# A change to a kernel

A Trainium2 kernel in raw Bass. Each change is traced through the code before it is run; then its result is given, and at the end why.

## The inputs

From the reference program:

~~~python
kernel_name = 'mk_flamingo_gated_d1_seqx_r4_15c073'
~~~

The reference program's inputs, by name, type and shape:

~~~text
x: float32 [4, 1024, 256]
ctx_1024: float32 [4, 77, 256]
fside_1xSxS2_0: float32 [1, 1024, 77]
g_xattn: float32 [1]
g_ffn: float32 [1]
L0_xattn_W1: float32 [256, 256]
L0_xattn_b1: float32 [256]
L0_xattn_W2: float32 [256, 256]
L0_xattn_b2: float32 [256]
L0_ffn_router_w: float32 [256, 8]
L0_ffn_router_b: float32 [8]
L0_ffn_w1: float32 [8, 256, 2048]
L0_ffn_w2: float32 [8, 1024, 256]
~~~

## The kernel

This version passes the check below. Parts that the changes do not touch are left out, as marked.

~~~python
from contextlib import ExitStack
import concourse.bass as bass
from concourse import mybir
FP32 = mybir.dt.float32
FP32R = mybir.dt.float32r
I32 = mybir.dt.int32
ALU = mybir.AluOpType
ACT = mybir.ActivationFunctionType
AX = mybir.AxisListType
P = 128
def flamingo_block(nc, x, ctx_kv, mask, g_xattn, g_ffn, w1, b1, w2, b2, router_w, router_b, e_w1, e_w2, out):
    B, S, D = x.shape
    KEYS = ctx_kv.shape[1]
    E, _, F2 = e_w1.shape
    F = F2 // 2
    DC = D // P
    NG = S // P
    N = B * S
    NT = N // P
    KB = B * KEYS
    EPS = 1e-5
    SCALE = float(D) ** -0.5
    ROW = D + 2
    MIN_TILES = 3
    PIECES = 3
    PW = F2
    EW = PIECES * PW
    MAXT = NT + MIN_TILES * (E - 1)
    COLS = MAXT + 2
    HALF = 512
    HC = HALF // P
    HOT = 8
    RES = 4
    XR = 4
    assert DC == 2 and F == 2 * HALF and (F // P) * D == PW and D * F2 == DC * P * PW
    x_groups = x.rearrange("b (s p) d -> s p b d", p=P)
    mask_groups = mask.rearrange("a (s p) k -> p (a s) k", p=P)
    out_rows = out.rearrange("b s d -> (b s) d")
    rows = nc.dram_tensor("residual_rows", (N, ROW), FP32).ap()
    rows_groups = rows.rearrange("(b s p) c -> s p b c", b=B, p=P)
    e_w1_pieces = e_w1.rearrange("e (k p) n -> (e k) p n", p=P)
    e_w2_pieces = e_w2.rearrange("e (c p) n -> e p c n", p=P)
    with ExitStack() as top:
        def buffers(stack, make):
            return lambda name, shape, dt=FP32: stack.enter_context(make(name, shape, dt))
        sb = buffers(top, nc.sbuf_tensor)
        def sem(name):
            return top.enter_context(nc.semaphore(name))
# ... lines 49 to 53 left out
        tanh_g = sb("tanh_g", [P, 2])
        idx_gather = sb("idx_gather", [P, COLS], I32)
        idx_scatter = sb("idx_scatter", [P, COLS], I32)
        gate_sorted = sb("gate_sorted", [P, COLS])
        tables = sb("tables", [4, P], I32)
# ... lines 59 to 109 left out
        before = sbr("before", [P, P])
# ... lines 111 to 146 left out
        ps2 = buffers(part2, nc.psum_tensor)
        idx_now = sb2("idx_now", [P, 2], I32)
        x_sorted = sb2("x_sorted", [P, ROW])
        x_norm = sb2("x_norm", [P, D])
        residual = sb2("residual", [P, RES * D])
        xt_hi = sb2("xt_hi", [P, DC, P], FP32R)
        xt_lo = sb2("xt_lo", [P, DC, P], FP32R)
        silu = sb2("silu", [P, 2, HALF])
        hidden = sb2("hidden", [P, 2, HALF])
        ht_hi = sb2("ht_hi", [P, 2, HALF], FP32R)
        ht_lo = sb2("ht_lo", [P, 2, HALF], FP32R)
        out_tile = sb2("out_tile", [P, D])
        pa = [ps2(f"pa{j}", [P, HALF]) for j in range(2)]
        pg = [ps2(f"pg{j}", [P, HALF]) for j in range(2)]
        ph = [ps2(f"ph{j}", [P, HALF]) for j in range(2)]
        py = ps2("py", [P, HALF])
        px = ps2("px", [P, HALF])
        part2.close()
        proj_loaded = sem("proj_loaded")
        misc_loaded = sem("misc_loaded")
        x_loaded = [sem(f"x_loaded{i}") for i in range(XR)]
        rows_stored = [sem(f"rows_stored{i}") for i in range(2)]
        piece_loaded = sem("piece_loaded")
        consts_ready = sem("consts_ready")
        tanh_ready = sem("tanh_ready")
        prep_pe = sem("prep_pe")
        prep_sb = sem("prep_sb")
        prep_dve = sem("prep_dve")
        bn1_ready = sem("bn1_ready")
        mv1_ready = sem("mv1_ready")
        pool_step = sem("pool_step")
        rstd1_ready = sem("rstd1_ready")
        mt_ready = sem("mt_ready")
        bias_ready = sem("bias_ready")
        tab_ready = sem("tab_ready")
        tab_psum = sem("tab_psum")
        rstd2_ready = sem("rstd2_ready")
        mask_c_ready = sem("mask_c_ready")
        xt1_psum = sem("xt1_psum")
        xt1_ready = sem("xt1_ready")
        scores_psum = sem("scores_psum")
        masked_ready = sem("masked_ready")
        max_ready = sem("max_ready")
        probs_ready = sem("probs_ready")
        pt_psum = sem("pt_psum")
        pt_ready = sem("pt_ready")
        inv_ready = sem("inv_ready")
        attn_psum = sem("attn_psum")
        x1_ready = sem("x1_ready")
        bn2_ready = sem("bn2_ready")
        mv2_ready = sem("mv2_ready")
        x1t_psum = sem("x1t_psum")
        x1t_ready = sem("x1t_ready")
        logits_psum = sem("logits_psum")
        logits_ready = sem("logits_ready")
        route_step = sem("route_step")
        route_pool = sem("route_pool")
        centered = sem("centered")
        gate_exp = sem("gate_exp")
        onehot_ready = sem("onehot_ready")
        ranks_psum = sem("ranks_psum")
        pos_ready = sem("pos_ready")
        gate_ready = sem("gate_ready")
        act_distance = sem("act_distance")
        act_slot_hot = sem("act_slot_hot")
        pool_slot_hot = sem("pool_slot_hot")
        tile_hot_ready = sem("tile_hot_ready")
        lists_step = sem("lists_step")
        lists_ready = sem("lists_ready")
        tables_ready = sem("tables_ready")
        w_hi_ready = sem("w_hi_ready")
        w_ready = sem("w_ready")
        idx_now_ready = sem("idx_now_ready")
        gathered = sem("gathered")
        res_ready = sem("res_ready")
        xnorm_ready = sem("xnorm_ready")
        xt_psum = sem("xt_psum")
        xhi_ready = sem("xhi_ready")
        xlo_ready = sem("xlo_ready")
        up_psum = [sem(f"up_psum{j}") for j in range(2)]
        silu_ready = [sem(f"silu_ready{j}") for j in range(2)]
        hidden_ready = [sem(f"hidden_ready{j}") for j in range(2)]
        ht_psum = [sem(f"ht_psum{j}") for j in range(2)]
        hhi_ready = [sem(f"hhi_ready{j}") for j in range(2)]
        hlo_ready = [sem(f"hlo_ready{j}") for j in range(2)]
        down_psum = [sem(f"down_psum{j}") for j in range(2)]
        out_ready = sem("out_ready")
        scattered = sem("scattered")
        NB = NT // HOT
        W_CHUNK = PW // 2
        QUARTERS = 4
        QW = PW // QUARTERS
        N_CHUNK = PIECES * PW // W_CHUNK
        block = top.enter_context(nc.Block())
        @block.sync
        def _(sp):
            sp.dma_start(ctx_in[:], ctx_kv.rearrange("b k d -> k b d")).then_inc(proj_loaded, 16)
            sp.dma_start(w1_in[:], w1.rearrange("(c p) d -> p c d", p=P)).then_inc(proj_loaded, 16)
            sp.dma_start(w2_in[:], w2.rearrange("(c p) d -> p c d", p=P)).then_inc(proj_loaded, 16)
            with nc.allow_non_contiguous_dma(reason="small vectors"):
                sp.dma_start(b1_in[:], b1.rearrange("(c p) -> p c", p=P)).then_inc(proj_loaded, 16)
                sp.dma_start(b2_in[:], b2.rearrange("(c p) -> p c", p=P)).then_inc(proj_loaded, 16)
            sp.dma_start(x_in[:, 0], x_groups[0]).then_inc(x_loaded[0], 16)
            sp.dma_start(gates_in[:, 0:1], g_xattn.partition_broadcast(P)).then_inc(misc_loaded, 16)
            sp.dma_start(gates_in[:, 1:2], g_ffn.partition_broadcast(P)).then_inc(misc_loaded, 16)
            sp.dma_start(mask_in[:], mask_groups).then_inc(misc_loaded, 16)
            sp.dma_start(router_in[:], router_w.rearrange("(c p) e -> p c e", p=P)).then_inc(misc_loaded, 16)
            sp.dma_start(router_b_all[:], router_b.partition_broadcast(P)).then_inc(misc_loaded, 16)
            for g in range(1, XR):
                sp.dma_start(x_in[:, g], x_groups[g]).then_inc(x_loaded[g], 16)
            for k in range(DC):
                if k:
                    sp.wait_ge(piece_loaded, 16 * k)
                sp.dma_start(staging[:, k * PW:(k + 1) * PW], e_w1_pieces[k]).then_inc(piece_loaded, 16)
            sp.wait_ge(piece_loaded, 16 * DC)
            sp.dma_start(staging[:, DC * PW:EW].rearrange("p (c n) -> p c n", n=D), e_w2_pieces[0]).then_inc(piece_loaded, 16)
            for g in range(NG):
                if g + XR < NG:
                    sp.wait_ge(x1_ready, 2 * (g + 1))
                    sp.dma_start(x_in[:, g % XR], x_groups[g + XR]).then_inc(x_loaded[g % XR], 16)
                sp.wait_ge(rstd2_ready, g + 1)
                sp.dma_start(rows_groups[g], x_row[:, g % 2]).then_inc(rows_stored[g % 2], 16)
            for p in range(PIECES, E * PIECES):
                e, k = divmod(p, PIECES)
                sp.wait_ge(w_ready, p + 1 - PIECES)
                sp.wait_ge(piece_loaded, 16 * p)
                at = staging[:, k * PW:(k + 1) * PW]
                if k < DC:
                    sp.dma_start(at, e_w1_pieces[e * DC + k]).then_inc(piece_loaded, 16)
                else:
                    sp.dma_start(at.rearrange("p (c n) -> p c n", n=D), e_w2_pieces[e]).then_inc(piece_loaded, 16)
        @block.gpsimd
        def _(pool):
            step = [0]
            def link(instruction):
                step[0] += 1
                instruction.then_inc(pool_step, 1)
                pool.wait_ge(pool_step, step[0])
            link(nc.gpsimd.memset(ident[:], 0.0))
            nc.gpsimd.affine_select(out=ident[:], in_=ident[:], compare_op=ALU.not_equal, fill=1.0, base=0,
                                    pattern=[[-1, P]], channel_multiplier=1).then_inc(consts_ready, 1)
            nc.gpsimd.memset(mean_of[:], 1.0 / D)
            nc.gpsimd.memset(minus_half[:], -0.5).then_inc(consts_ready, 1)
            def norm1(g):
                r = g % 2
                pool.wait_ge(mv1_ready, g + 1)
                if g >= 2:
                    pool.wait_ge(masked_ready, g - 1)
                link(nc.gpsimd.tensor_scalar(var_eps[:, 0, r], mv1[:, r, :, 1], EPS, None, ALU.add))
                nc.gpsimd.tensor_tensor(out=rstd1[:, r], in0=var_eps[:, 0, r], in1=minus_half[:],
                                        op=ALU.pow).then_inc(rstd1_ready, 1)
            def mask1(g):
                if g == 0:
                    pool.wait_ge(misc_loaded, 80)
                    pool.wait_ge(bias_ready, 1)
                if g >= 2:
                    pool.wait_ge(masked_ready, g - 1)
                nc.gpsimd.tensor_tensor(out=mask_c[:, g % 2], in0=bias_c[:].rearrange("p (b k) -> p b k", b=B),
                                        in1=mask_in[:, g:g + 1, :].to_broadcast([P, B, KEYS]),
                                        op=ALU.add).then_inc(mask_c_ready, 1)
            def norm2(g):
                r = g % 2
                pool.wait_ge(mv2_ready, g + 1)
                link(nc.gpsimd.tensor_scalar(var_eps[:, 1, r], mv2[:, r, :, 1], EPS, None, ALU.add))
                link(nc.gpsimd.tensor_tensor(out=rstd2[:, g], in0=var_eps[:, 1, r], in1=minus_half[:], op=ALU.pow))
                nc.gpsimd.tensor_copy(x_row[:, r, :, D + 1], rstd2[:, g])
                nc.gpsimd.tensor_tensor(out=x_row[:, r, :, D], in0=mv2[:, r, :, 0], in1=rstd2[:, g],
                                        op=ALU.mult).then_inc(rstd2_ready, 1)
            def low0(c):
                pool.wait_ge(w_hi_ready, c + 1)
                at = slice(c * W_CHUNK, (c + 1) * W_CHUNK)
                lo = nc.gpsimd.tensor_tensor(out=w_lo[:, at], in0=staging[:, at], in1=w_hi[:, at].bitcast(FP32),
                                             op=ALU.subtract)
                if c % 2:
                    lo.then_inc(w_ready, 1)
            norm1(0)
            for i in range(1, NG + 2):
                if i - 1 < NG:
                    mask1(i - 1)
                if i < NG:
                    norm1(i)
                if 0 <= i - 2 < NG:
                    norm2(i - 2)
                if 0 <= i - 2 < N_CHUNK:
                    low0(i - 2)
            rstep = [0]
            def rlink(instruction):
                rstep[0] += 1
                instruction.then_inc(route_pool, 1)
                pool.wait_ge(route_pool, rstep[0])
            rlink(nc.gpsimd.memset(before[:], 1.0))
            nc.gpsimd.affine_select(out=before[:], in_=before[:], compare_op=ALU.is_gt, fill=0.0, base=0,
                                    pattern=[[1, P]], channel_multiplier=-1)
            nc.gpsimd.memset(ones[:], 1.0)
            nc.gpsimd.memset(ones_wide[:], 1.0)
            nc.gpsimd.iota(part_iota[:], [[0, 1]], base=0, channel_multiplier=1, allow_small_or_imprecise_dtypes=True)
            nc.gpsimd.iota(slot_iota[:], [[1, P]], base=0, channel_multiplier=0, allow_small_or_imprecise_dtypes=True)
            nc.gpsimd.iota(expert_m8[:], [[1, E]], base=-E, channel_multiplier=0, allow_small_or_imprecise_dtypes=True)
            nc.gpsimd.iota(token_mN[:].rearrange("p (g b) -> p g b", b=B), [[P, NG], [S, B]], base=-N,
                           channel_multiplier=1, allow_small_or_imprecise_dtypes=True)
            nc.gpsimd.iota(col_of_tile[:], [[1, COLS]], base=0, channel_multiplier=0,
                           allow_small_or_imprecise_dtypes=True).then_inc(consts_ready, 1)
            pool.wait_ge(pos_ready, 1)
            pool.wait_ge(consts_ready, 3)
            for t in range((NB - 1) * HOT, NT):
                last = nc.gpsimd.tensor_scalar(slot_hot[:, t], slot_iota[:], pos_f[:, 1, t:t + 1], None, ALU.is_equal)
            last.then_inc(pool_slot_hot, 1)
            pool.wait_ge(lists_ready, 2)
            pool.wait_ge(tables_ready, 1)
            for i in range(2):
                pool.wait_ge(rows_stored[i], 16 * (NG // 2))
            last_tile = pool.value_load(last_sorted[:, 0:1], min_val=E * MIN_TILES - 1, max_val=MAXT - 1)
            total = pool.snap(last_tile + 1)
            def last_row(t):
                return N - 1 if isinstance(t, int) else pool.snap((t >> 6) + (N - 1))
            def gather(t, now):
                nc.gpsimd.tensor_copy(idx_now[:, 0:1], idx_gather[:, bass.ds(t, 1)]).then_inc(idx_now_ready, 1)
                pool.wait_ge(idx_now_ready, now + 1)
                pool.indirect_dma_start(x_sorted[:], None, rows, bass.IndirectOffsetOnAxis(ap=idx_now[:, 0:1], axis=0),
                                        bounds_check=last_row(t), oob_is_err=False).then_inc(gathered, 16)
            def scatter(t, now):
                pool.wait_ge(out_ready, t + 2)
                nc.gpsimd.tensor_copy(idx_now[:, 1:2], idx_scatter[:, bass.ds(t, 1)]).then_inc(idx_now_ready, 1)
                pool.wait_ge(idx_now_ready, now + 1)
                pool.indirect_dma_start(out_rows, bass.IndirectOffsetOnAxis(ap=idx_now[:, 1:2], axis=0), out_tile[:],
                                        None, bounds_check=last_row(t), oob_is_err=False).then_inc(scattered, 16)
            def low_part(t):
                piece = pool.value_load(tile_piece[:, bass.ds(t, 1)], min_val=0, max_val=E * PIECES - 1)
                with pool.If(piece > 0):
                    src = pool.snap((piece % PIECES) * PW)
                    dst = pool.snap(((piece // PIECES) & 1) * EW + src)
                    pool.wait_ge(w_hi_ready, piece + (N_CHUNK - PIECES + 1))
                    for q in range(QUARTERS):
                        lo = nc.gpsimd.tensor_tensor(out=w_lo[:, bass.ds(dst + q * QW, QW)],
                                                     in0=staging[:, bass.ds(src + q * QW, QW)],
                                                     in1=w_hi[:, bass.ds(dst + q * QW, QW)].bitcast(FP32),
                                                     op=ALU.subtract)
                    lo.then_inc(w_ready, 1)
            for t in range(3):
                if t:
                    pool.wait_ge(xnorm_ready, t)
                    pool.wait_ge(res_ready, t)
                gather(t, t)
            low_part(0)
            with pool.Fori(1, total) as t:
                pool.wait_ge(xnorm_ready, t + 2)
                pool.wait_ge(res_ready, t + 2)
                gather(t + 2, t * 2 + 1)
                scatter(t - 1, t * 2 + 2)
                low_part(t)
            scatter(last_tile, total * 2 + 1)
            pool.wait_ge(gathered, total * 16 + 32)
            pool.wait_ge(scattered, total * 16)
        @block.scalar
        def _(act):
            act.wait_ge(misc_loaded, 80)
            nc.scalar.activation(tanh_g[:], gates_in[:], ACT.Tanh).then_inc(tanh_ready, 1)
            act.wait_ge(prep_pe, 1)
            nc.scalar.copy(w2_t[:], ps_q[0][:].rearrange("p (c d) -> p c d", c=DC)).then_inc(prep_sb, 1)
            act.wait_ge(prep_pe, 2)
            nc.scalar.copy(ctx_t[:, 0], ps_x[0][:, 0:KB]).then_inc(prep_sb, 1)
            act.wait_ge(prep_pe, 4)
            nc.scalar.copy(m_t[:], ps_p[:].rearrange("p (c d) -> p c d", c=DC)).then_inc(mt_ready, 1)
            act.wait_ge(prep_pe, 6)
            act.wait_ge(prep_dve, 4)
            nc.scalar.activation(kp_t[:, 0], ps_q[0][:, 0:KB], ACT.Identity, bias=bq[:, 0:1]).then_inc(prep_sb, 1)
            act.wait_ge(prep_pe, 8)
            nc.scalar.mul(keys_t[:, 0], ps_x[0][:, 0:KB], SCALE).then_inc(prep_sb, 1)
            def high0(c):
                if c % 2 == 0:
                    act.wait_ge(piece_loaded, 16 * (c // 2 + 1))
                at = slice(c * W_CHUNK, (c + 1) * W_CHUNK)
                nc.scalar.copy(w_hi[:, at], staging[:, at]).then_inc(w_hi_ready, 1)
            def copy_xt(g):
                act.wait_ge(xt1_psum, g + 1)
                if g:
                    act.wait_ge(scores_psum, g)
                for k in range(DC):
                    last = nc.scalar.copy(x_t[:, k], ps_q[k][:])
                last.then_inc(xt1_ready, 1)
            def copy_pt(g):
                act.wait_ge(pt_psum, g + 1)
                if g:
                    act.wait_ge(attn_psum, 2 * g)
                nc.scalar.copy(probs_t[:], ps_p[0:KEYS, :]).then_inc(pt_ready, 1)
            def copy_x1t(g):
                act.wait_ge(x1t_psum, g + 1)
                if g:
                    act.wait_ge(logits_psum, g)
                for k in range(DC):
                    last = nc.scalar.copy(x1_t[:, k], ps_x[k][:])
                last.then_inc(x1t_ready, 1)
            def softmax(g):
                r = g % 2
                act.wait_ge(max_ready, g + 1)
                if g >= 2:
                    act.wait_ge(pt_psum, g - 1)
                    act.wait_ge(inv_ready, g - 1)
                for b in range(B):
                    last = nc.scalar.activation(probs[:, r, b], masked[:, b], ACT.Exp, bias=neg_max[:, r, b:b + 1],
                                                accum_out=prob_sum[:, r, b:b + 1])
                last.then_inc(probs_ready, 1)
            for i in range(1, NG + 3):
                if i - 1 < NG:
                    copy_xt(i - 1)
                if 0 <= i - 2 < NG:
                    copy_pt(i - 2)
                if 0 <= i - 3 < NG:
                    copy_x1t(i - 3)
                if i - 1 < NG:
                    softmax(i - 1)
                if i - 1 < N_CHUNK:
                    high0(i - 1)
            act.wait_ge(centered, 1)
            nc.scalar.activation(work_b[:], work_b[:], ACT.Exp).then_inc(gate_exp, 1)
            act.wait_ge(pos_ready, 1)
            act.wait_ge(consts_ready, 3)
            for n in range(1, NB - 1):
                for t in range(n * HOT, (n + 1) * HOT):
                    last = nc.scalar.activation(slot_hot[:, t], slot_iota[:], ACT.Abs, bias=pos_f[:, 1, t:t + 1], scale=-1.0)
                last.then_inc(act_distance, 1)
                act.wait_ge(act_distance, n)
                batch = slot_hot[:, n * HOT:(n + 1) * HOT]
                nc.scalar.activation(batch, batch, ACT.Relu, bias=ones[:, 0:1], scale=-1.0).then_inc(act_slot_hot, 1)
            act.wait_ge(tab_psum, 1)
            nc.scalar.copy(tables[:], ps_l[0:4, 0:P]).then_inc(tables_ready, 1)
            act.wait_ge(tables_ready, 1)
            last_tile = act.value_load(last_sorted[:, 0:1], min_val=E * MIN_TILES - 1, max_val=MAXT - 1)
            total = act.snap(last_tile + 1)
            def x_high(t):
                act.wait_ge(xt_psum, t + 1)
                nc.scalar.copy(xt_hi[:], px[:, 0:D].rearrange("p (k n) -> p k n", k=DC)).then_inc(xhi_ready, 1)
            def residual_copy(t):
                act.wait_ge(gathered, t * 16 + 16)
                act.wait_ge(gathered, t * 16 + 16)
                nc.scalar.copy(residual[:, bass.ds((t & (RES - 1)) * D, D)], x_sorted[:, 0:D]).then_inc(res_ready, 1)
            def gate_half(t, j, start):
                act.wait_ge(up_psum[j], t + 1)
                if not start:
                    act.wait_ge(hidden_ready[j], t)
                nc.scalar.activation(silu[:, j], pa[j][:], ACT.Silu).then_inc(silu_ready[j], 1)
            def h_high(t, j, start):
                act.wait_ge(ht_psum[j], t + 1)
                if not start:
                    act.wait_ge(down_psum[j], t + j)
                nc.scalar.copy(ht_hi[:, j], ph[j][:]).then_inc(hhi_ready[j], 1)
            residual_copy(0)
            x_high(0)
            def tile(t, start):
                gate_half(t, 0, start)
                residual_copy(t + 1)
                act.wait_ge(up_psum[1], t + 1)
                x_high(t + 1)
                gate_half(t, 1, start)
                piece = act.value_load(tile_piece[:, bass.ds(t, 1)], min_val=0, max_val=E * PIECES - 1)
                first = act.value_load(tile_first[:, bass.ds(t, 1)], min_val=0, max_val=MAXT)
                h_high(t, 0, start)
                with act.If(piece > 0):
                    slot = ((piece // PIECES) & 1) * EW
                    src = (piece % PIECES) * PW
                    act.wait_ge(down_psum[1], first + 1)
                    act.wait_ge(piece_loaded, (piece + 1) * 16)
                    act.wait_ge(piece_loaded, (piece + 1) * 16)
                    nc.scalar.copy(w_hi[:, bass.ds(slot + src, PW)], staging[:, bass.ds(src, PW)]).then_inc(w_hi_ready, 1)
                h_high(t, 1, start)
            tile(0, True)
            with act.Fori(1, total) as t:
                tile(t, False)
        @block.vector
        def _(dve):
            dve.wait_ge(proj_loaded, 80)
            nc.vector.tensor_reduce(w1_mean[:, 0], w1_in[:], AX.X, ALU.add).then_inc(prep_dve, 1)
            dve.wait_ge(prep_dve, 1)
            nc.vector.tensor_scalar(w1_mean[:, 1], w1_mean[:, 0], 1.0 / D, None, ALU.mult).then_inc(prep_dve, 1)
            dve.wait_ge(prep_dve, 2)
            nc.vector.tensor_tensor(out=w1_c[:], in0=w1_in[:], in1=w1_mean[:, 1].unsqueeze(2).to_broadcast([P, DC, D]),
                                    op=ALU.subtract).then_inc(prep_dve, 1)
            dve.wait_ge(prep_pe, 2)
            nc.vector.tensor_copy(ctx_t[:, 1], ps_x[1][:, 0:KB]).then_inc(prep_sb, 1)
            dve.wait_ge(tanh_ready, 1)
            nc.vector.tensor_scalar(values[:], ctx_in[:], tanh_g[0:KEYS, 0:1], None, ALU.mult)
            dve.wait_ge(prep_pe, 3)
            nc.vector.tensor_tensor(out=router_c[:], in0=router_in[:],
                                    in1=ps_o[:, 1, 0:E].unsqueeze(1).to_broadcast([P, DC, E]), op=ALU.subtract)
            dve.wait_ge(prep_pe, 4)
            nc.vector.tensor_tensor(out=bq[:], in0=ps_l[:, 0:DC], in1=b2_in[:], op=ALU.add).then_inc(prep_dve, 1)
            dve.wait_ge(prep_dve, 4)
            nc.vector.tensor_copy(bq_wide[:], bq[:].unsqueeze(2).to_broadcast([P, DC, P])).then_inc(prep_dve, 1)
            dve.wait_ge(prep_pe, 5)
            nc.vector.tensor_copy(m_c[:], ps_s[:].rearrange("p (c d) -> p c d", c=DC)).then_inc(prep_sb, 1)
            dve.wait_ge(prep_pe, 6)
            nc.vector.tensor_scalar(kp_t[:, 1], ps_q[1][:, 0:KB], bq[:, 1:2], None, ALU.add).then_inc(prep_sb, 1)
            def last_of_preparation():
                dve.wait_ge(prep_pe, 7)
                nc.vector.tensor_scalar(bias_c[:], ps_o[:].rearrange("p a d -> p (a d)")[:, 0:KB], SCALE, None,
                                        ALU.mult).then_inc(bias_ready, 1)
                dve.wait_ge(prep_pe, 8)
                nc.vector.tensor_scalar(keys_t[:, 1], ps_x[1][:, 0:KB], SCALE, None, ALU.mult).then_inc(prep_sb, 1)
            def stats1(g):
                r = g % 2
                dve.wait_ge(x_loaded[g % XR], 16 * (g // XR + 1))
                for b in range(B):
                    last = nc.vector.bn_stats(bn1[:, r, b], x_in[:, g % XR, b])
                last.then_inc(bn1_ready, 1)
                dve.wait_ge(bn1_ready, g + 1)
                if g >= 2:
                    dve.wait_ge(rstd1_ready, g - 1)
                for b in range(B):
                    last = nc.vector.bn_aggr(mv1[:, r, b], bn1[:, r, b])
                last.then_inc(mv1_ready, 1)
            def mask_and_max(g):
                r = g % 2
                dve.wait_ge(scores_psum, g + 1)
                dve.wait_ge(mask_c_ready, g + 1)
                if g:
                    dve.wait_ge(probs_ready, g)
                dve.wait_ge(rstd1_ready, g + 1)
                for b in range(B):
                    last = nc.vector.scalar_tensor_tensor(out=masked[:, b], in0=ps_s[:, b * KEYS:(b + 1) * KEYS],
                                                          scalar=rstd1[:, r, b:b + 1], in1=mask_c[:, r, b],
                                                          op0=ALU.mult, op1=ALU.add)
                last.then_inc(masked_ready, 1)
                dve.wait_ge(masked_ready, g + 1)
                nc.vector.tensor_reduce(neg_max[:, r], masked[:], AX.X, ALU.max, negate=True).then_inc(max_ready, 1)
            def invert_sums(g):
                r = g % 2
                dve.wait_ge(probs_ready, g + 1)
                nc.vector.reciprocal(prob_inv[:, r], prob_sum[:, r]).then_inc(inv_ready, 1)
                dve.wait_ge(inv_ready, g + 1)
            def add_attention(g, half):
                r = g % 2
                dve.wait_ge(attn_psum, 2 * g + half + 1)
                if half == 0 and g >= 2:
                    dve.wait_ge(rows_stored[r], 16 * (g // 2))
                    dve.wait_ge(x1t_psum, g - 1)
                for b in range(2 * half, 2 * half + 2):
                    last = nc.vector.scalar_tensor_tensor(out=x_row[:, r, b, 0:D], in0=ps_o[:, b % 2],
                                                          scalar=prob_inv[:, r, b:b + 1], in1=x_in[:, g % XR, b],
                                                          op0=ALU.mult, op1=ALU.add)
                last.then_inc(x1_ready, 1)
            def stats2(g):
                r = g % 2
                dve.wait_ge(x1_ready, 2 * (g + 1))
                for b in range(B):
                    last = nc.vector.bn_stats(bn2[:, r, b], x_row[:, r, b, 0:D])
                last.then_inc(bn2_ready, 1)
                dve.wait_ge(bn2_ready, g + 1)
                if g >= 2:
                    dve.wait_ge(rstd2_ready, g - 1)
                for b in range(B):
                    last = nc.vector.bn_aggr(mv2[:, r, b], bn2[:, r, b])
                last.then_inc(mv2_ready, 1)
            def keep_logits(g):
                dve.wait_ge(logits_psum, g + 1)
                nc.vector.tensor_copy(logits[:, g * B:(g + 1) * B], ps_l[:, 0:B * E].rearrange("p (b e) -> p b e", b=B)
                                      ).then_inc(logits_ready, 1)
# ... lines 603 to 618 left out
            def link(instruction):
                step[0] += 1
                instruction.then_inc(route_step, 1)
                dve.wait_ge(route_step, step[0])
            def over_experts(v):
                return v.unsqueeze(2).to_broadcast([P, NT, E])
            def over_tiles(v):
                return v.unsqueeze(1).to_broadcast([P, NT, E])
            dve.wait_ge(logits_ready, NG)
            dve.wait_ge(rstd2_ready, NG)
# ... lines 629 to 641 left out
            link(nc.vector.reciprocal(first[:], best[:]))
            link(nc.vector.tensor_scalar(gate[:], first[:], tanh_g[:, 1:2], None, ALU.mult))
            dve.wait_ge(ranks_psum, 1)
            link(nc.vector.tensor_tensor_scan(cum[:], ones_wide[:], ps_q[1][:, 0:E * NT], 0.0, ALU.mult, ALU.add))
# ... lines 646 to 648 left out
            link(nc.vector.scalar_tensor_tensor(out=counts_i[:], in0=starts[:, 1:E + 1], scalar=float(P - 1),
                                                in1=starts[:, 0:E], op0=ALU.add, op1=ALU.subtract))
            link(nc.vector.tensor_scalar(tiles_i[:], counts_i[:], 7, None, ALU.arith_shift_right))
            link(nc.vector.tensor_scalar(tiles_f[:], tiles_i[:], float(MIN_TILES), None, ALU.max))
            link(nc.vector.tensor_tensor_scan(bounds[:, 1:E + 1], ones_wide[:, 0:E], tiles_f[:], 0.0, ALU.mult, ALU.add))
            link(nc.vector.scalar_tensor_tensor(out=shift[:], in0=bounds[:, 0:E], scalar=float(P), in1=starts[:, 0:E],
# ... lines 655 to 663 left out
            link(nc.vector.tensor_copy(pos_i[:, 0], first[:]))
            nc.vector.tensor_scalar(pos_i[:, 1], pos_i[:, 0], 7, None, ALU.arith_shift_right)
            link(nc.vector.tensor_scalar(pos_i[:, 2], pos_i[:, 0], P - 1, None, ALU.bitwise_and))
            nc.vector.tensor_copy(pos_f[:], pos_i[:, 1:3]).then_inc(pos_ready, 1)
            dve.wait_ge(pos_ready, 1)
            link(nc.vector.tensor_scalar(tab_w[:, 0], bounds[:, 0:E], part_iota[:], None, ALU.is_le))
            link(nc.vector.tensor_tensor(out=tab_w[:, 1], in0=tab_w[:, 0], in1=bounds[:, 0:E], op=ALU.mult))
            nc.vector.tensor_reduce(tab_k[:, 0:1], tab_w[:, 0], AX.X, ALU.add)
# ... lines 672 to 675 left out
            link(nc.vector.scalar_tensor_tensor(out=tab_k[:, 2:3], in0=tab_k[:, 1:2], scalar=float(PIECES),
                                                in1=tab_k[:, 2:3], op0=ALU.is_lt, op1=ALU.mult))
            nc.vector.tensor_scalar(tab[:, 0:1], tab_k[:, 0:1], -1.0, None, ALU.add)
            nc.vector.tensor_scalar(tab[:, 3:4], bounds[:, E:E + 1], -1.0, None, ALU.add)
            nc.vector.scalar_tensor_tensor(out=tab[:, 2:3], in0=tab_k[:, 2:3], scalar=float(E * PIECES),
                                           in1=tab_k[:, 2:3], op0=ALU.is_lt, op1=ALU.mult).then_inc(tab_ready, 1)
# ... lines 682 to 695 left out
            dve.wait_ge(lists_step, 1)
            nc.vector.tensor_scalar(idx_gather[:], ps_s[:, 0:COLS], float(N), float(N - 1), ALU.add, ALU.min).then_inc(lists_ready, 1)
            nc.vector.tensor_scalar(idx_scatter[:], ps_s[:, 0:COLS], float(N), None, ALU.add)
            nc.vector.tensor_copy(gate_sorted[:], ps_s[:, COLS:2 * COLS]).then_inc(lists_ready, 1)
            dve.wait_ge(lists_ready, 2)
            dve.wait_ge(tables_ready, 1)
            last_tile = dve.value_load(last_sorted[:, 0:1], min_val=E * MIN_TILES - 1, max_val=MAXT - 1)
            total = dve.snap(last_tile + 1)
            def norm(t):
                dve.wait_ge(gathered, t * 16 + 16)
                if not (isinstance(t, int) and t == 0):
                    dve.wait_ge(xt_psum, t)
                nc.vector.tensor_scalar(x_norm[:], x_sorted[:, 0:D], x_sorted[:, D + 1:D + 2], x_sorted[:, D:D + 1],
                                        ALU.mult, ALU.subtract).then_inc(xnorm_ready, 1)
            def x_low(t):
                dve.wait_ge(xhi_ready, t + 1)
                nc.vector.tensor_tensor(out=xt_lo[:], in0=px[:, 0:D].rearrange("p (k n) -> p k n", k=DC),
                                        in1=xt_hi[:].bitcast(FP32), op=ALU.subtract).then_inc(xlo_ready, 1)
            def multiply(t, j, start):
                dve.wait_ge(silu_ready[j], t + 1)
                if not start:
                    dve.wait_ge(ht_psum[j], t)
                nc.vector.tensor_tensor(out=hidden[:, j], in0=pg[j][:], in1=silu[:, j], op=ALU.mult
                                        ).then_inc(hidden_ready[j], 1)
            def h_low(t, j):
                dve.wait_ge(hhi_ready[j], t + 1)
                nc.vector.tensor_tensor(out=ht_lo[:, j], in0=ph[j][:], in1=ht_hi[:, j].bitcast(FP32),
                                        op=ALU.subtract).then_inc(hlo_ready[j], 1)
            def finish(t):
                if not (isinstance(t, int) and t == 0):
                    dve.wait_ge(scattered, t * 16)
                dve.wait_ge(down_psum[1], t + 2)
                nc.vector.scalar_tensor_tensor(out=out_tile[:], in0=py[:, 0:D], scalar=gate_sorted[:, bass.ds(t, 1)],
                                               in1=residual[:, bass.ds((t & (RES - 1)) * D, D)], op0=ALU.mult,
                                               op1=ALU.add).then_inc(out_ready, 1)
            def tile(t, start):
                multiply(t, 0, start)
                norm(t + 1)
                x_low(t + 1)
                multiply(t, 1, start)
                h_low(t, 0)
                if not start:
                    finish(t - 1)
                h_low(t, 1)
# ... lines 740 to 742 left out
            tile(0, True)
            tile(1, False)
            with dve.Fori(2, total) as t:
                tile(t, False)
            finish(last_tile)
        @block.tensor
        def _(pe):
# ... lines 750 to 798 left out
            def transpose_tokens(g):
                pe.wait_ge(x_loaded[g % XR], 16 * (g // XR + 1))
                if g:
                    pe.wait_ge(xt1_ready, g)
                for k in range(DC):
                    for b in range(B):
                        last = nc.tensor.transpose(ps_q[k][:, b * P:(b + 1) * P], x_in[:, g % XR, b, k * P:(k + 1) * P],
                                                   ident[:])
                last.then_inc(xt1_psum, 1)
            def transpose_probs(g):
                pe.wait_ge(probs_ready, g + 1)
                if g:
                    pe.wait_ge(pt_ready, g)
                for b in range(B):
                    last = nc.tensor.transpose(ps_p[0:KEYS, b * P:(b + 1) * P], probs[:, g % 2, b], ident[:])
                last.then_inc(pt_psum, 1)
            def transpose_x1(g):
                pe.wait_ge(x1_ready, 2 * (g + 1))
                if g:
                    pe.wait_ge(x1t_ready, g)
                for k in range(DC):
                    for b in range(B):
                        last = nc.tensor.transpose(ps_x[k][:, b * P:(b + 1) * P], x_row[:, g % 2, b, k * P:(k + 1) * P],
                                                   ident[:])
                last.then_inc(x1t_psum, 1)
            def scores(g):
                pe.wait_ge(xt1_ready, g + 1)
                if g:
                    pe.wait_ge(masked_ready, g)
                for b in range(B):
                    for k in range(DC):
                        last = mm(ps_s[:, b * KEYS:(b + 1) * KEYS], x_t[:, k, b * P:(b + 1) * P],
                                  keys_t[:, k, b * KEYS:(b + 1) * KEYS], start=k == 0, stop=k == DC - 1)
                last.then_inc(scores_psum, 1)
            def attend(g, half):
                if half == 0:
                    pe.wait_ge(pt_ready, g + 1)
                if g or half:
                    pe.wait_ge(x1_ready, 2 * g + half)
                for b in range(2 * half, 2 * half + 2):
                    last = mm(ps_o[:, b % 2], probs_t[:, b * P:(b + 1) * P], values[:, b], start=True, stop=True)
                last.then_inc(attn_psum, 1)
            def route_logits(g):
                pe.wait_ge(x1t_ready, g + 1)
                if g:
                    pe.wait_ge(logits_ready, g)
                for b in range(B):
                    for k in range(DC):
                        last = mm(ps_l[:, b * E:(b + 1) * E], x1_t[:, k, b * P:(b + 1) * P], router_c[:, k],
                                  start=k == 0, stop=k == DC - 1)
                last.then_inc(logits_psum, 1)
# ... lines 850 to 881 left out
            last.then_inc(lists_step, 1)
            pe.wait_ge(lists_ready, 2)
            pe.wait_ge(tables_ready, 1)
            last_tile = pe.value_load(last_sorted[:, 0:1], min_val=E * MIN_TILES - 1, max_val=MAXT - 1)
            total = pe.snap(last_tile + 1)
            def transpose_x(t):
                pe.wait_ge(xnorm_ready, t + 1)
                for k in range(DC):
                    last = nc.tensor.transpose(px[:, k * P:(k + 1) * P], x_norm[:, k * P:(k + 1) * P], ident[:])
                last.then_inc(xt_psum, 1)
            def up(t, j, slot):
                if j == 0:
                    pe.wait_ge(xlo_ready, t + 1)
                n = 0
                for k in range(DC):
                    for xt, ws in ((xt_hi, (w_hi, w_lo)), (xt_lo, (w_hi,))):
                        for w in ws:
                            for ps, col in ((pa[j], j * HALF), (pg[j], F + j * HALF)):
                                last = mm(ps[:], xt[:, k], w[:, bass.ds(slot + (k * PW + col), HALF)], start=n == 0,
                                          stop=n == 3 * DC - 1)
                            n += 1
                last.then_inc(up_psum[j], 1)
            def transpose_h(t, j, start=False):
                pe.wait_ge(hidden_ready[j], t + 1)
                if j == 0 and not start:
                    pe.wait_ge(hlo_ready[0], t)
                for c in range(HC):
                    last = nc.tensor.transpose(ph[j][:, c * P:(c + 1) * P], hidden[:, j, c * P:(c + 1) * P], ident[:])
                last.then_inc(ht_psum[j], 1)
            def down(t, j, slot):
                n = 0
                for c in range(HC):
                    for ht, ws in ((ht_hi, (w_hi, w_lo)), (ht_lo, (w_hi,))):
                        for w in ws:
                            last = mm(py[:, 0:D], ht[:, j, c * P:(c + 1) * P],
                                      w[:, bass.ds(slot + (DC * PW + (j * HC + c) * D), D)],
                                      start=j == 0 and n == 0, stop=j == 1 and n == 3 * HC - 1)
                            n += 1
                last.then_inc(down_psum[j], 1)
# ... lines 921 to 930 left out
            pe.reg_mov(expert_old, 0)
            with pe.Fori(1, total) as t:
                now = pe.snap(expert_now)
                old = pe.snap(expert_old)
                pe.wait_ge(w_ready, now * PIECES + DC)
                up(t, 0, (now & 1) * EW)
                transpose_h(t - 1, 1)
                up(t, 1, (now & 1) * EW)
                following = pe.value_load(tile_expert[:, bass.ds(t + 1, 1)], min_val=0, max_val=E - 1)
                transpose_x(t + 1)
                transpose_h(t, 0)
# ... lines 942 to 945 left out
                down(t - 1, 1, (old & 1) * EW)
                pe.reg_mov(expert_old, now)
                pe.reg_mov(expert_now, following)
            old = pe.snap(expert_old)
            transpose_h(last_tile, 1)
            pe.wait_ge(hlo_ready[0], last_tile + 1)
            pe.wait_ge(out_ready, last_tile + 1)
            pe.wait_ge(w_ready, old * PIECES + PIECES)
            down(last_tile, 0, (old & 1) * EW)
            pe.wait_ge(hlo_ready[1], last_tile + 1)
            down(last_tile, 1, (old & 1) * EW)
_INS = ['x', 'ctx_1024', 'fside_1xSxS2_0', 'g_xattn', 'g_ffn', 'L0_xattn_W1', 'L0_xattn_b1', 'L0_xattn_W2',
        'L0_xattn_b2', 'L0_ffn_router_w', 'L0_ffn_router_b', 'L0_ffn_w1', 'L0_ffn_w2']
def kernel(**inputs):
    import numpy as np
    import concourse.bacc as bacc
    from concourse.bass_utils import run_bass_kernel_spmd
    nc = bacc.Bacc("TRN2", target_bir_lowering=False, num_devices=1)
    arrays, args = {}, []
    for name in _INS:
        a = np.ascontiguousarray(inputs[name])
        arrays[f"in_{name}"] = a
        args.append(nc.dram_tensor(f"in_{name}", a.shape, mybir.dt.from_np(a.dtype), kind="ExternalInput").ap())
    x = inputs["x"]
    args.append(nc.dram_tensor("out_0", x.shape, mybir.dt.from_np(np.dtype("float32")), kind="ExternalOutput").ap())
    flamingo_block(nc, *args)
    r = run_bass_kernel_spmd(nc, [arrays], core_ids=[0])
    return r.results[0]["out_0"]
~~~

## The check

Each version is built for the chip and then run in the instruction-level simulator with its race detector on. The run must end, and the outputs must be finite and agree with the reference within bounds. A version can fail by a data race, a semaphore race, a deadlock, NaN or inf, wrong values, a read of memory that it has not written, or a refusal by the build. The simulator fills memory that was never written with NaN and refuses most reads of bytes that still belong to an earlier tile.

## Change 1, to the kernel above

~~~diff
--- before.py
+++ after.py
@@ -351,23 +351,32 @@
             for t in range((NB - 1) * HOT, NT):
                 last = nc.gpsimd.tensor_scalar(slot_hot[:, t], slot_iota[:], pos_f[:, 1, t:t + 1], None, ALU.is_equal)
             last.then_inc(pool_slot_hot, 1)
+            def gather_rows(t, index):
+                pool.indirect_dma_start(x_sorted[:], None, rows, bass.IndirectOffsetOnAxis(ap=index, axis=0),
+                                        bounds_check=last_row(t), oob_is_err=False).then_inc(gathered, 16)
+            def last_row(t):
+                return N - 1 if isinstance(t, int) else pool.snap((t >> 6) + (N - 1))
+            for i in range(2):
+                pool.wait_ge(rows_stored[i], 16 * (NG // 2))
+            pool.wait_ge(lists_ready, 1)
+            for t in range(3):
+                if t:
+                    pool.wait_ge(xnorm_ready, t)
+                    pool.wait_ge(res_ready, t)
+                gather_rows(t, idx_gather[:, t:t + 1])
             pool.wait_ge(lists_ready, 2)
             pool.wait_ge(tables_ready, 1)
-            for i in range(2):
-                pool.wait_ge(rows_stored[i], 16 * (NG // 2))
             last_tile = pool.value_load(last_sorted[:, 0:1], min_val=E * MIN_TILES - 1, max_val=MAXT - 1)
             total = pool.snap(last_tile + 1)
-            def last_row(t):
-                return N - 1 if isinstance(t, int) else pool.snap((t >> 6) + (N - 1))
-            def gather(t, now):
-                nc.gpsimd.tensor_copy(idx_now[:, 0:1], idx_gather[:, bass.ds(t, 1)]).then_inc(idx_now_ready, 1)
-                pool.wait_ge(idx_now_ready, now + 1)
-                pool.indirect_dma_start(x_sorted[:], None, rows, bass.IndirectOffsetOnAxis(ap=idx_now[:, 0:1], axis=0),
-                                        bounds_check=last_row(t), oob_is_err=False).then_inc(gathered, 16)
-            def scatter(t, now):
+            def index_copies(t):
+                pool.wait_ge(gathered, t * 16 + 32)
+                if not (isinstance(t, int) and t == 1):
+                    pool.wait_ge(scattered, t * 16 - 16)
+                nc.gpsimd.tensor_copy(idx_now[:, 0:1], idx_gather[:, bass.ds(t + 2, 1)]).then_inc(idx_now_ready, 1)
+                nc.gpsimd.tensor_copy(idx_now[:, 1:2], idx_scatter[:, bass.ds(t - 1, 1)]).then_inc(idx_now_ready, 1)
+                pool.wait_ge(idx_now_ready, t * 2)
+            def scatter(t):
                 pool.wait_ge(out_ready, t + 2)
-                nc.gpsimd.tensor_copy(idx_now[:, 1:2], idx_scatter[:, bass.ds(t, 1)]).then_inc(idx_now_ready, 1)
-                pool.wait_ge(idx_now_ready, now + 1)
                 pool.indirect_dma_start(out_rows, bass.IndirectOffsetOnAxis(ap=idx_now[:, 1:2], axis=0), out_tile[:],
                                         None, bounds_check=last_row(t), oob_is_err=False).then_inc(scattered, 16)
             def low_part(t):
@@ -382,19 +391,18 @@
                                                      in1=w_hi[:, bass.ds(dst + q * QW, QW)].bitcast(FP32),
                                                      op=ALU.subtract)
                     lo.then_inc(w_ready, 1)
-            for t in range(3):
-                if t:
-                    pool.wait_ge(xnorm_ready, t)
-                    pool.wait_ge(res_ready, t)
-                gather(t, t)
             low_part(0)
             with pool.Fori(1, total) as t:
+                index_copies(t)
                 pool.wait_ge(xnorm_ready, t + 2)
                 pool.wait_ge(res_ready, t + 2)
-                gather(t + 2, t * 2 + 1)
-                scatter(t - 1, t * 2 + 2)
+                gather_rows(t + 2, idx_now[:, 0:1])
+                scatter(t - 1)
                 low_part(t)
-            scatter(last_tile, total * 2 + 1)
+            pool.wait_ge(scattered, last_tile * 16)
+            nc.gpsimd.tensor_copy(idx_now[:, 1:2], idx_scatter[:, bass.ds(last_tile, 1)]).then_inc(idx_now_ready, 1)
+            pool.wait_ge(idx_now_ready, last_tile * 2 + 1)
+            scatter(last_tile)
             pool.wait_ge(gathered, total * 16 + 32)
             pool.wait_ge(scattered, total * 16)
         @block.scalar
~~~

### Trace

1. Hunks in order.
 - Pool, after `pool_slot_hot`: `gather_rows(t, index)` is new and `last_row` moves up. The `rows_stored` waits move before a new `lists_ready >= 1` wait. Gathers 0, 1, 2 now run there, with `idx_gather[:, t:t + 1]` as the index operand. `lists_ready >= 2` and `tables_ready >= 1` follow them.
 - `gather(t, now)` is replaced by `index_copies(t)`, which waits on `gathered` and `scattered`, writes both columns of `idx_now`, and waits on `idx_now_ready`. `scatter` loses its copy.
 - The old three-gather loop is gone. The Fori body begins with `index_copies(t)`, and the tail has its own copy before `scatter(last_tile)`.

2. Who writes `idx_gather` before the first gather? DVE runs `tensor_scalar(idx_gather...)` with `.then_inc(lists_ready, 1)`, then the `idx_scatter` op without an increment, then the `gate_sorted` copy with the second increment. The first increment sits on the op that writes `idx_gather`. Both come from DVE, which the Trainium skill describes as a strict FIFO queue, and the later producer is on the same engine, so `lists_ready >= 1` can only be met first by the `idx_gather` op. The increment is attached to the producing instruction, so it marks completion. Values are `min(N + v, N-1)`, in range for bound `N - 1`. `idx_gather` is not rewritten afterwards, so an in-flight gather reads stable bytes.

3. Is the new index operand legal? It is `[P, 1]` I32 with a row of COLS elements; the old one was `[P, 1]` with a row of 2. Partitions come from dim 0 in both, and the start is a multiple of 4 bytes. The columns 0, 1, 2 exist. `last_row` is defined before the first call, and integer t returns `N - 1` with no register.

4. `x_sorted` is a part 2 buffer and may share bytes with part 1 buffers, and its first write now precedes `lists_ready >= 2` and `tables_ready`. Which part 1 SBUF access could still be open?
 - DVE between increments 1 and 2: reads `ps_s` only, writes `idx_scatter` and `gate_sorted`, both from `sb`, the top stack.
 - ACT's table copy: reads `ps_l`, writes `tables`, top stack. Its earlier `slot_hot` batches are read by the list matmuls, whose last one increments `lists_step`, on which DVE waits before writing `idx_gather`.
 - PE: its last printed instruction before `pe.wait_ge(lists_ready, 2)` is the one with `lists_step`. Matmuls complete in program order, so its earlier SBUF reads are finished.
 - Pool's own `slot_hot` part: published by `pool_slot_hot`. The waits for it and for `act_slot_hot` lie in left-out lines (partly left out: kernel), but those matmuls need both inputs.
 - Stores of `x_row`: both `rows_stored` waits stand before the gathers, which also covers the DRAM reads of `rows`.
 No printed part 1 SBUF access remains. The gathers touch no PSUM, so dropping `tables_ready` exposes no bank.

5. Can gathers 1 and 2 block before Pool reads the tables? Gather 1 needs `xnorm_ready >= 1` and `res_ready >= 1`. ACT reaches `residual_copy(0)` after `tables_ready`, which ACT itself raises from `tab_psum`. DVE needs `lists_ready`, `tables_ready` and `gathered >= 16`. Nothing there needs a later Pool instruction. Gather 2 needs `norm(1)` in `tile(0)`, behind `multiply(0, 0)`, hence `up(0, 0)`, using expert 0 pieces written by `low0` earlier. The old order also held `low_part(0)` until after gather 2, and the chain above shows no dependence on it. No cycle.

6. Is each overwrite of `x_sorted` ordered? Gather 1 waits for one norm and one residual copy, gather 2 for two of each. In the loop, gather t+2 waits for t+2 of each, meaning tiles 0 to t+1 are consumed. At t=1 that is 3 and 3, covering gather 2. Only one gather is in flight, so increments on `gathered` do not mix; this meets the Trainium skill's warning about two DMAs sharing a semaphore.

7. `index_copies` by hand.
 - t=1: gathers 0, 1, 2 were issued, 48; the wait is 1*16+32 = 48. t is a loop register, so the `scattered` wait is emitted with value 0, already met. Copies read `idx_gather[:, 3]` and `idx_scatter[:, 0]`; `idx_now_ready` goes 0 to 2, wait 2.
 - t=5: gathers 0..6 give 112, wait 112. Scatters 0..3 give 64, wait 64. `idx_now_ready` reaches 10, wait 10.
 - t=last_tile=L: gathers 0..L+1 give 16L+32; scatters 0..L-2 give 16(L-1). Both equal the waits. Column L+2 is at most MAXT+1 = COLS-1.
 So both previous index readers have finished before either column is rewritten.

8. Could the two unwaited neighbouring copies race? They write columns 0 and 1 and read different tensors. The wait needs both increments, so no single one can satisfy it. The Trainium skill warns that Pool cores are not synchronised between instructions; neither copy reads the other, and the DMAs follow the completion wait. `idx_scatter` is ready because `lists_ready >= 2` precedes the loop.

9. Can the earlier waits deadlock the loop? At iteration t the wait on gather t+1 has that DMA already issued, and scatter t-2 was issued in iteration t-1. Neither needs anything more from Pool. Then scatter(t-1) waits `out_ready >= t+1`, from `finish(t-1)`, which sits in DVE `tile(t)`. That tile needs `norm(t+1)`, whose gather was issued the trip before. The loop body still issues gather t+2 before the scatter. The offset of one in `out_ready` and `down_psum[1]` has its initial increments in left-out lines, and is untouched.

10. Tail: scatters 0..L-1 give 16L, and the wait is `last_tile * 16`. `idx_now_ready` is 2L, one copy makes it 2L+1, matching the wait. `scatter(last_tile)` waits `out_ready >= L+2`. Final waits: gathers 0..L+1 are total+1+1 in number, so 16*total+32; scatters are total, so 16*total. Both match.

11. `low_part(0)` and its `value_load` remain behind `tables_ready >= 1`, and so does the `last_sorted` load. `w_ready` and `w_hi_ready` counts do not change. No SBUF is added.

12. Nothing found fails. The riskiest new access is gather 0 writing `x_sorted` at `lists_ready >= 1`; it is closed by `dve.wait_ge(lists_step, 1)` ahead of the `idx_gather` op together with the moved `rows_stored` waits. The index overwrite is closed by `pool.wait_ge(gathered, t * 16 + 32)` and the `scattered` wait. Some doubt remains over the unseen buffer layout. The forecast is that the version passes.

Verdict before the run: it passes the check (chance of passing: 87 in 100).

### Result

The version passed the check.

## Why change 1 passed

A near version failed with a data race:

~~~text
RaceCondition: Single-core race (core 0)
WRITE(idx_now) without proper synchronization with prior op READ(idx_now) that updates gathered to 64, but this WRITE only waited on gathered >= 48.
Prior Instruction I-448 :  PL DMACopy out=[dt.float32@x_sorted_set:[[258, 128], [1, 258]]] in=[dt.float32@residual_rows_set:[[258, 4096], [1, 258]], dt.int32@idx_now_set:[[2, 128], [1, 1]], R[Pool_tmp_446]] queue=qPoolDynamic mode=Copy oob_is_err=False cce_op=AluOpType.bypass single_packet=False ant_dge_precooked=False  update:S[gathered]+=16
[cut]
~~~

From that version to this one:

~~~diff
--- before.py
+++ after.py
@@ -370,4 +370,7 @@
             total = pool.snap(last_tile + 1)
             def index_copies(t):
+                pool.wait_ge(gathered, t * 16 + 32)
+                if not (isinstance(t, int) and t == 1):
+                    pool.wait_ge(scattered, t * 16 - 16)
                 nc.gpsimd.tensor_copy(idx_now[:, 0:1], idx_gather[:, bass.ds(t + 2, 1)]).then_inc(idx_now_ready, 1)
                 nc.gpsimd.tensor_copy(idx_now[:, 1:2], idx_scatter[:, bass.ds(t - 1, 1)]).then_inc(idx_now_ready, 1)
@@ -397,6 +400,7 @@
                 scatter(t - 1)
                 low_part(t)
+            pool.wait_ge(scattered, last_tile * 16)
             nc.gpsimd.tensor_copy(idx_now[:, 1:2], idx_scatter[:, bass.ds(last_tile, 1)]).then_inc(idx_now_ready, 1)
-            pool.wait_ge(idx_now_ready, total * 2 - 1)
+            pool.wait_ge(idx_now_ready, last_tile * 2 + 1)
             scatter(last_tile)
             pool.wait_ge(gathered, total * 16 + 32)
~~~

`index_copies(t)` rewrites `idx_now` at the top of each trip, while indirect DMAs from the trip before may still be reading it. In the earlier kernel the gather's copy stood behind `xnorm_ready >= t + 2`. DVE raises that only after `gathered` shows gathers 0 to t+1 complete. The scatter's copy stood behind `out_ready`, and `finish` waits on `scattered` first. Moving both copies ahead of those waits removed that cover.

The near version shows it. In its trip t=1, `gather_rows(3, ...)` brings `gathered` to 64. At t=2 the write of `idx_now` was ordered only behind 48, which matches the message. The 48 likely came through `xnorm_ready >= 3` in trip 1.

Here `pool.wait_ge(gathered, t * 16 + 32)` asks for 64 at t=2. `pool.wait_ge(scattered, t * 16 - 16)` asks for 16, covering scatter 0. The tail's `last_tile * 16` covers scatters 0 to last_tile-1. The scatter side alone without its waits is not run.

The rule comes from the message and the DMA page: an operand of a DMA may be overwritten once its full completion count has been waited for. The early first gather holds because `lists_ready >= 1` is raised by the op that writes `idx_gather`, after `dve.wait_ge(lists_step, 1)`, and both `rows_stored` waits precede it.

On a chip. No chip run of this version is shown, and a pass in the simulator leaves that open.

The trace in hindsight. The forecast was right. Step 7 decided it: its counts 48 at t=1 and 16L+32 at the last trip match the issued gathers.

Step 10 is false: "gathers 0..L+1 are total+1+1 in number". The last trip issues gather L+2, so gathers 0 to L+2 are issued, L+3 = total+2 of them; 0 to L+1 are only total+1. The final wait `total * 16 + 32` equals 16 * (total + 2), so the conclusion stands.

Step 4 rested partly on left-out list matmuls and buffer layout, and step 5 on the left-out start of DVE and PE. The pass settles those doubts for the simulator only.

To carry over. When a copy into a DMA's index buffer is hoisted above waits that used to precede it, check that the new place waits for the completion count of the last DMA that read each column, in the loop and in the tail.
